# A change to a kernel

A Trainium2 kernel in raw Bass for eight cores. Each change is traced through the code before it is run; then its result is given, and at the end why.

## The inputs

From the reference program:

~~~python
kernel_name = 'mk_seq_preln_d2_jaxref_r8_fe4e90'
~~~

The reference program's inputs, by name, type and shape, before any split over the cores:

~~~text
L0_attn_hidden_states: float32 [4, 512, 256]
L0_attn_Wq: float32 [256, 2048]
L0_attn_Wk: float32 [256, 2048]
L0_attn_Wv: float32 [256, 2048]
L0_attn_conv_q: float32 [2048, 4]
L0_attn_conv_k: float32 [2048, 4]
L0_attn_conv_v: float32 [2048, 4]
L0_attn_Wf1: float32 [256, 128]
L0_attn_Wf2: float32 [128, 128]
L0_attn_Wb: float32 [256, 16]
L0_attn_A_log: float32 [16]
L0_attn_dt_bias: float32 [128]
L0_attn_Wg: float32 [256, 2048]
L0_attn_bg: float32 [2048]
L0_attn_norm_w: float32 [128]
L0_attn_Wo: float32 [2048, 256]
L0_ffn_router_w: float32 [256, 8]
L0_ffn_gate_w: float32 [8, 256, 256]
L0_ffn_up_w: float32 [8, 256, 256]
L0_ffn_down_w: float32 [8, 256, 256]
L0_ffn_shared_gate_w: float32 [256, 256]
L0_ffn_shared_up_w: float32 [256, 256]
L0_ffn_shared_down_w: float32 [256, 256]
L1_attn_Wq: float32 [256, 256]
L1_attn_bq: float32 [256]
L1_attn_Wk: float32 [256, 256]
L1_attn_bk: float32 [256]
L1_attn_Wv: float32 [256, 256]
L1_attn_bv: float32 [256]
L1_attn_Wo: float32 [256, 256]
L1_attn_bo: float32 [256]
L1_attn_slopes: float32 [16]
L1_ffn_positions: int32 [2, 128]
L1_ffn_ln1_w: float32 [256]
L1_ffn_ln2_w: float32 [256]
L1_ffn_q_w: float32 [3072, 256]
L1_ffn_kv_w: float32 [4160, 256]
L1_ffn_o_w: float32 [256, 2048]
L1_ffn_gate_w: float32 [16, 256]
L1_ffn_w1: float32 [16, 352, 256]
L1_ffn_w2: float32 [16, 256, 176]
L1_ffn_sh_gu_w: float32 [704, 256]
L1_ffn_sh_down_w: float32 [256, 352]
~~~

## The kernel

This version passes the check below. Parts that the changes do not touch are left out, as marked.

~~~python
from contextlib import ExitStack
import numpy as np
from concourse import mybir
P = 128
F32 = mybir.dt.float32
BF16 = mybir.dt.bfloat16
I32 = mybir.dt.int32
ALU = mybir.AluOpType
ACT = mybir.ActivationFunctionType
AX_X = mybir.AxisListType.X
B, T, D = 4, 512, 256
CORES = 8
PAIR = CORES // B
TPB = T // P
# ... lines 15 to 18 left out
H = 16
BANK = 512
DH = 128
NG = 8
TAPS = 4
LEVELS = 7
HALF = P // 2
SMALL = 5
NEAR = 1 << SMALL
NEARS = P // NEAR
SLOTS = 4
GROUPS = H // SLOTS
CELLS = SLOTS * TPB
# ... lines 32 to 35 left out
SLOT = 32
# ... lines 37 to 44 left out
    def sem(name):
        return ctx.enter_context(nc.semaphore(name))
# ... lines 47 to 51 left out
        sb, ps, sem = pools(nc, ctx)
# ... lines 53 to 64 left out
def norm_block(nc, tag, X, XT, ident, eps, rms_weight=None, kept=None, rows_out=None, rms_eps=None,
# ... lines 66 to 68 left out
    with ExitStack() as ctx:
        sb, ps, sem = pools(nc, ctx)
# ... lines 71 to 74 left out
        scale = sb(tag + "scale", [P, tiles])
# ... lines 76 to 78 left out
        if kept is not None:
            scale, shift = kept
# ... lines 81 to 90 left out
        w_loaded = sem(tag + "w_loaded")
# ... lines 92 to 100 left out
        def _(dve):
# ... lines 102 to 133 left out
            if rms:
                dve.wait_ge(w_loaded, 16)
# ... lines 136 to 152 left out
        def _(act):
# ... lines 154 to 157 left out
            for t in range(tiles):
                nc.scalar.activation(xn[t][:, :], X[:, t, :], ACT.Identity, bias=f_shift[:, t:t + 1],
                                     scale=f_scale[:, t:t + 1]).then_inc(xn_ready, 1)
# ... lines 161 to 172 left out
        sb, ps, sem = pools(nc, ctx)
# ... lines 174 to 188 left out
class DeltaWeights:
    CONSTS = 4
    def __init__(self, nc, ctx, w, consts):
        sb, ps, sem = pools(nc, ctx)
        self.W = sb("W", [P, 4, KC, SLOTS * DH])
        self.bg = sb("bg", [P, SLOTS * DH])
        self.cw = sb("cw", [P, 3, H, TAPS])
        self.nw = sb("nw", [P, 1])
        self.mask = sb("mask", [P, SMALL, NEAR // 2])
# ... lines 198 to 207 stand in the diff
        src = self.w["L0_attn_Wg"].rearrange("(c p) n -> p c n", p=P)
        eng.dma_start(self.W[:, 3, :, :], src[:, :, group_columns(grp)]).then_inc(self.g_loaded, 16)
        eng.dma_start(self.bg[:, :], self.w["L0_attn_bg"].rearrange("(a n) -> a n", a=1)[:, group_columns(grp)]
# ... lines 211 to 217 stand in the diff
        self.load_gate(eng, 0)
def group_columns(grp):
    return slice(grp * SLOTS * DH, (grp + 1) * SLOTS * DH)
class Units:
    def __init__(self, tiles, written, order):
        self.tiles, self.written = tiles, written
        self.place = {x: n for n, (x, _) in enumerate(order)}
        self.taken = [t for _, t in order]
    def tile(self, x):
        return self.tiles[self.place[x] % len(self.tiles)]
# ... lines 228 to 230 left out
    def full(self, x):
        return self.written, self.place[x] + 1
def delta_block(nc, X, XT, beta, ident, decay_dram, w, dw, gw):
# ... lines 234 to 239 stand in the diff
        W, cw, nw, bg = gw.W, gw.cw, gw.nw, gw.bg
        mask, near_eye = gw.mask, gw.near_eye
        wo = sb("wo", [P, SLOTS, D])
        vkq = [sb(nm, [P, WIDE]) for nm in ("VT", "KT", "QT")]
# ... lines 244 to 246 left out
        ktm = sb("ktm", [P, CELLS, DH])
# ... lines 248 to 250 left out
        Bc = [sb(f"Bc{l}", [P, CELLS, NEAR]) for l in range(SMALL)]
        Qd = sb("Qd", [P, CELLS, P])
        LL = sb("LL", [P, SMALL, CELLS, NEAR])
        Aqc = sb("Aqc", [P, CELLS, NEAR])
        Tc = LL[:, SMALL - 1, :, :]
        Rc = sb("Rc", [P, CELLS, NEAR])
# ... lines 257 to 260 left out
        R = sb("R", [P, CELLS, P])
        Aqk = sb("Aqk", [P, CELLS, P])
        S = [sb(f"S{j}", [P, SLOTS, DH]) for j in range(2)]
# ... lines 264 to 287 left out
        bankT = ps("bankT", [P, BANK])
        bankZ = ps("bankZ", [P, BANK])
# ... lines 290 to 295 stand in the diff
        d_b_mm = sem("d_b_mm")
        d_z = sem("d_z")
# ... lines 298 to 305 left out
        const_set, zero_set = sem("const_set"), sem("zero_set")
# ... lines 307 to 312 left out
        squared = sem("squared")
        scaled, q_scaled, q_last = sem("scaled"), sem("q_scaled"), sem("q_last")
        norm_ready = sem("norm_ready")
        bv_ready, ktm_ready = sem("bv_ready"), sem("ktm_ready")
        diag_ready, pairs_ready, b_ready = sem("diag_ready"), sem("pairs_ready"), sem("b_ready")
        b_turned, b_scaled, pairs_taken = sem("b_turned"), sem("b_scaled"), sem("pairs_taken")
        L_taken, p_taken = sem("L_taken"), sem("p_taken")
        near_pairs_ready, far_pairs_ready = sem("near_pairs_ready"), sem("far_pairs_ready")
        join_y_ready, far_y_ready = sem("join_y_ready"), sem("far_y_ready")
        Q_turned, R_ready = sem("Q_turned"), sem("R_ready")
        aqk_spread, tm_spread, R_spread = sem("aqk_spread"), sem("tm_spread"), sem("R_spread")
        Q_spread, R_cleared = sem("Q_spread"), sem("R_cleared")
# ... lines 325 to 336 left out
        def p_units():
# ... lines 338 to 342 left out
            for g in range(GROUPS):
                more = g < GROUPS - 1
# ... lines 345 to 349 left out
                order += [(("kt", g, b), (ktm_ready, SLOTS * g + b + 1)) for b in range(SLOTS)]
                for c in range(TPB):
                    if more:
# ... lines 353 to 355 left out
                    if more and c >= 2:
                        order += [out(g, c - 2)]
                if not more:
                    order += [out(g, c) for c in range(TPB - 2)]
            return order + [out(GROUPS - 1, TPB - 2), out(GROUPS - 1, TPB - 1)]
        def q_units():
# ... lines 362 to 369 stand in the diff
        def product(g, l, h, q):
            return ("p", g, l, h, q), (p_taken, 4 * (SMALL * g + l) + 2 * h + q + 1)
# ... lines 372 to 388 left out
        def t_units():
            order = []
            for g in range(GROUPS):
                order += [(("norm", g, m), (squared, 2 * SLOTS * g + m + 1)) for m in range(0, 2 * SLOTS, 2)]
# ... lines 393 to 397 left out
        def z_units():
            def turn(g, c):
# ... lines 400 to 408 stand in the diff
        PU = Units(bankP, P_written, p_units())
        QU = Units(bankQ, Q_written, q_units())
        YU = Units([bankY], Y_written, y_units())
        DU = Units([bankD], D_written, d_units())
# ... lines 413 to 416 left out
        lev = slots[8:8 + LEVELS]
# ... lines 418 to 425 left out
        def flat(ap):
            return ap.rearrange("p a b -> p (a b)")
        def near(j):
            return slice(NEAR * j, NEAR * (j + 1))
# ... lines 430 to 449 left out
        def _(sp):
# ... lines 451 to 453 left out
            sp.wait_ge(lev_ready, LEVELS + 1)
            sp.dma_start(decay_dram[LEVELS], pref).then_inc(lev_stored, 16)
            sp.dma_start(decay_dram[LEVELS + 1], suf).then_inc(lev_stored, 16)
            sp.wait_ge(lev_stored, 16 * (LEVELS + 2))
            def body(grp, more):
                def load_decay(k):
                    if k >= 2:
                        sp.wait_ge(scaled, NL * grp + k - 2 + 1)
                        sp.wait_ge(q_scaled, LEVELS * grp + k - 2 + 1)
                    elif grp and k == 0:
                        sp.wait_ge(*PU.full(("kt", grp - 1, SLOTS - 1)))
                    elif grp:
                        sp.wait_ge(q_last, grp)
                    for b in range(SLOTS):
# ... lines 468 to 480 stand in the diff
                             ).then_inc(wo_loaded, 16)
                for k in range(LEVELS, NL):
                    load_decay(k)
                if more:
                    sp.wait_ge(gate_added, TPB * (grp + 1))
                    gw.load_gate(sp, grp + 1)
            groups(body)
        @block.gpsimd
        def _(pool):
# ... lines 490 to 518 left out
            def scale(k, grp):
                d = dec[:, k % 2, :]
                pool.wait_ge(dec_loaded[k % 2], loads_of(grp, k))
                if k < LEVELS:
                    if k >= 2:
                        pool.wait_ge(*QU.full(("pairs", grp, k - 2)))
                    elif grp and k:
                        pool.wait_ge(*DU.full(("o", grp - 1, TPB - 1)))
                    elif grp:
                        pool.wait_ge(*QU.full(("far", grp - 1, SLOTS - 1)))
                    by_head(KQ[k % 2][:, 0, :], KT[:, :], d).then_inc(scaled, 1)
                elif k == LEVELS:
                    pool.wait_ge(*QU.full(("near", grp, 1)))
                    nc.gpsimd.tensor_copy(pend[:, :], d.rearrange("p (t n) -> p t n", n=P)[:, :, P - 1])
                    by_head(KQP[:, 0, :], KT[:, :], d).then_inc(scaled, 1)
                    by_head(KQP[:, 1, :], QT[:, :], d).then_inc(q_last, 1)
                else:
                    by_head(d, KT[:, :], d).then_inc(scaled, 1)
            def norms(which, grp):
                pool.wait_ge(squared, 2 * SLOTS * grp + SLOTS * (which + 1))
# ... lines 539 to 551 left out
            def scale_y(c, grp):
# ... lines 553 to 556 left out
                                        ALU.mult).then_inc(ysc_ready, 1)
                pool.wait_ge(ysc_ready, TPB * grp + c + 1)
                nc.gpsimd.tensor_tensor(y1[c % 2][:, :, :], y1[c % 2][:, :, :],
                                        yscale[:, c, :].unsqueeze(2).broadcast_to([P, SLOTS, DH]),
                                        ALU.mult).then_inc(y_scaled, 1)
            pool.wait_ge(silu_done, 2 * SLOTS)
            scale(0, 0)
            def body(grp, more):
# ... lines 565 to 578 stand in the diff
                    if more and c >= TPB - 2:
                        pool.wait_ge(silu_done, PRE * (grp + 1) + 2 * SLOTS)
                        scale(c - (TPB - 2), grp + 1)
            groups(body)
        @block.scalar
        def _(act):
            act.wait_ge(const_loaded, 16 * gw.CONSTS)
            def tap(n, g):
                k, b = divmod(n, SLOTS)
                x = ("proj", g, n)
                act.wait_ge(*PU.full(x))
                nc.scalar.activation(vkq[k][:, b * T:(b + 1) * T], PU.tile(x)[:, :], ACT.Copy,
                                     scale=cw[:, k, SLOTS * g + b, TAPS - 1:TAPS]).then_inc(tap_done, 1)
# ... lines 592 to 595 left out
                nc.scalar.activation(v, v, ACT.Silu).then_inc(silu_done, 1)
            act.wait_ge(d_f_mm, 1)
# ... lines 598 to 604 stand in the diff
            act.wait_ge(d_act, 1)
            nc.scalar.activation(u, lg, ACT.Exp, scale=-1.0).then_inc(d_act, 1)
# ... lines 607 to 610 left out
            nc.scalar.activation(pref, z, ACT.Exp, scale=nrate[:, 0:1]).then_inc(d_act, 1)
# ... lines 612 to 620 left out
            act.wait_ge(zero_set, 4)
            def take_y(grp, c):
                x = ("turn", grp, c)
                act.wait_ge(*ZU.full(x))
                if c >= 2:
                    act.wait_ge(*PU.full(("out", grp, c - 2)))
                nc.scalar.activation(flat(yT[c % 2][:, :, :]), bankZ[:, :], ACT.Copy,
                                     scale=nw[:, 0:1]).then_inc(yT_ready, 1)
            def body(grp, more):
                def squares(m):
                    units = norm_units(m)
                    x = ("norm", grp, m)
                    act.wait_ge(*units.full(x))
                    for i in range(4):
                        v = units.tile(x)[:, i * P:(i + 1) * P]
                        last = nc.scalar.activation(v, v, ACT.Square, accum_out=sq[:, 4 * m + i:4 * m + i + 1])
                    last.then_inc(squared, 1)
# ... lines 638 to 641 left out
                def spread_q(l, h):
                    act.wait_ge(Q_turned, 2 * (SMALL * grp + l) + h + 1)
# ... lines 644 to 656 stand in the diff
                    i = slice(EIGHT * h, EIGHT * (h + 1))
                    bank = QU.tile(x)[:, :].rearrange("p (i w n) -> p w i n", i=EIGHT, w=2)
                    nc.scalar.activation(B5[:, i, :], bank[:, 0], ACT.Copy)
                    nc.scalar.activation(Aqk[near(0), i, near(1)], bank[near(0), 1], ACT.Copy)
                    nc.scalar.activation(Aqk[near(2), i, near(3)], bank[near(2), 1], ACT.Copy
                                         ).then_inc(near_pairs_ready, 1)
                def take_far(b):
                    x = ("far", grp, b)
                    act.wait_ge(*QU.full(x))
                    i = slice(TPB * b, TPB * (b + 1))
                    bank = QU.tile(x)[LOWER, :].rearrange("p (i w n) -> p w i n", i=TPB, w=2)
                    nc.scalar.activation(BY[LOWER, i, :], bank[:, 0], ACT.Copy)
# ... lines 669 to 725 stand in the diff
                        tap(early - 1, grp + 1)
                    act.wait_ge(*TU.full(("u", grp, c)))
                    nc.scalar.activation(flat(U[:, :, :]), bankT[:, :], ACT.Copy,
                                         scale=-1.0 if c else 1.0).then_inc(U_ready, 1)
                    if more:
# ... lines 731 to 753 left out
        def _(pe):
            def mm(out, lhsT, rhs, first=True, last=True):
                return nc.tensor.matmul(out, lhsT, rhs, start=first, stop=last)
            def project_part(n, g, c):
                k, b = divmod(n, SLOTS)
                x = ("proj", g, n)
                if c == 0:
                    pe.wait_ge(*PU.free(x))
# ... lines 762 to 773 left out
            def y_out(grp, c):
                x = ("out", grp, c)
                pe.wait_ge(yT_ready, TPB * grp + c + 1)
                pe.wait_ge(*PU.free(x))
                for b in range(SLOTS):
                    last = mm(PU.tile(x)[:, 0:D], yT[c % 2][:, b, :], wo[:, b, :], b == 0, b == SLOTS - 1)
                last.then_inc(P_written, 1)
            pe.wait_ge(dw.loaded, 16 * dw.LOADS)
# ... lines 782 to 788 stand in the diff
            project(1, 0)
            for t in range(TPB):
                for c in range(KC):
                    last = mm(acc_b[:, t, :], XT[:, c, t * P:(t + 1) * P], dw.wb[:, c, :], c == 0, c == KC - 1)
# ... lines 793 to 795 left out
            pe.wait_ge(zero_set, 4)
            pe.wait_ge(const_loaded, 16 * gw.CONSTS)
            pe.wait_ge(d_act, 5)
            def body(grp, more):
                def gates(b, c):
                    units = gate_units(b)
                    x = ("gate", grp, b)
                    if c == 0:
                        pe.wait_ge(*units.free(x))
                    last = mm(units.tile(x)[:, :], XT[:, c, b * P:(b + 1) * P], W[:, 3, c, :], c == 0, c == KC - 1)
                    if c == KC - 1:
                        last.then_inc(units.written, 1)
                def norm(m):
                    which, b = divmod(m, SLOTS)
                    units = norm_units(m)
                    x = ("norm", grp, m)
                    pe.wait_ge(silu_done, PRE * grp + SLOTS * (1 + which) + b + 1)
                    pe.wait_ge(*units.free(x))
                    for i in range(4):
                        t = 4 * b + i
                        last = nc.tensor.transpose(units.tile(x)[:, i * P:(i + 1) * P],
                                                   (KT, QT)[which][:, t * P:(t + 1) * P], ident[:, :])
                    last.then_inc(units.written, 1)
                def turn_values(b):
                    x = ("vt", grp, b)
                    pe.wait_ge(*PU.free(x))
# ... lines 822 to 828 left out
                def diagonal():
                    x = ("diag", grp)
                    pe.wait_ge(silu_done, PRE * (grp + 1))
                    pe.wait_ge(*QU.free(x))
                    for t in range(CELLS):
                        for j in range(NEARS):
                            last = mm(QU.tile(x)[near(j), t * NEAR:(t + 1) * NEAR], KT[:, tokens(t, j)],
                                      QT[:, tokens(t, j)])
                    last.then_inc(Q_written, 1)
                def pairs(l, b):
                    x = ("pairs", grp, l)
                    s = 1 << l
                    if b == 0:
                        pe.wait_ge(scaled, NL * grp + l + 1)
                        pe.wait_ge(q_scaled, LEVELS * grp + l + 1)
                        pe.wait_ge(*QU.free(x))
                    for t in range(TPB * b, TPB * (b + 1)):
                        for j in range(NEARS):
                            out = QU.tile(x)[near(j), t * NEAR:(t + 1) * NEAR]
                            kq = KQ[l % 2][:, :, tokens(t, j)]
                            last = mm(out.rearrange("p (w n s) -> p w n s", w=2, s=s), kq[:, 0, :],
# ... lines 850 to 855 stand in the diff
                    pe.wait_ge(q_scaled, LEVELS * grp + SMALL + 1)
                    pe.wait_ge(*QU.free(x))
                    for i in range(EIGHT):
                        t = EIGHT * h + i
                        for rows_ in (LOWER, UPPER):
                            of = t * P + rows_.start
                            out = QU.tile(x)[rows_, i * HALF:(i + 1) * HALF]
                            last = mm(out.rearrange("p (w n) -> p w n", w=2), KQ[SMALL % 2][:, 0, of:of + HALF],
                                      KQ[SMALL % 2][:, :, of + NEAR:of + HALF])
                    last.then_inc(Q_written, 1)
                def far_pairs(b):
                    x = ("far", grp, b)
                    pe.wait_ge(scaled, NL * grp + LEVELS)
                    pe.wait_ge(q_scaled, LEVELS * (grp + 1))
                    pe.wait_ge(*QU.free(x))
                    for i in range(TPB):
                        of = (TPB * b + i) * P
                        out = QU.tile(x)[LOWER, i * P:(i + 1) * P]
                        last = mm(out.rearrange("p (w n) -> p w n", w=2), KQ[0][:, 0, of:of + HALF],
                                  KQ[0][:, :, of + HALF:of + P])
                    last.then_inc(Q_written, 1)
                def eliminate(l, h):
# ... lines 878 to 882 left out
                    levels = slice(l, SMALL) if l else slice(0, SMALL - 1)
                    wide = NEAR * (levels.stop - levels.start)
                    for q in range(2):
                        x, units = ("p", grp, l, h, q), product_units(h)[q]
# ... lines 887 to 892 stand in the diff
                                          LL[:, levels, t, :])
                        last.then_inc(units.written, 1)
                def join_a():
                    pe.wait_ge(near_pairs_ready, 2 * (grp + 1))
                    pe.wait_ge(p_taken, 4 * SMALL * (grp + 1))
                    pe.wait_ge(*YU.free(("join", grp)))
                    for t in range(CELLS):
                        for j in (0, 2):
                            last = mm(bankY[near(j + 1), t * NEAR:(t + 1) * NEAR], B5[near(j), t, :], Tc[near(j), t, :])
                    last.then_inc(Y_written, 1)
                def join_b():
                    pe.wait_ge(join_y_ready, grp + 1)
                    pe.wait_ge(R_ready, grp + 1)
                    pe.wait_ge(*DU.free(("join", grp)))
# ... lines 907 to 924 left out
                def far_b(h):
                    pe.wait_ge(far_y_ready, 2 * grp + h + 1)
                    pe.wait_ge(R_spread, grp + 1)
                    pe.wait_ge(r_joined, grp + 1)
                    pe.wait_ge(*TU.free(("far", grp, h)))
                    for i in range(EIGHT):
                        t = EIGHT * h + i
                        last = mm(bankT[LOWER, i * HALF:(i + 1) * HALF], BY[UPPER, t, :], R[UPPER, t, UPPER])
                    last.then_inc(T_written, 1)
                def turn_keys(b):
                    x = ("kt", grp, b)
                    pe.wait_ge(scaled, NL * grp + LEVELS + 1)
                    pe.wait_ge(*PU.free(x))
                    for i in range(4):
                        t = 4 * b + i
                        last = nc.tensor.transpose(PU.tile(x)[:, i * P:(i + 1) * P], dec[:, 0, t * P:(t + 1) * P],
                                                   ident[:, :])
                    last.then_inc(P_written, 1)
# ... lines 943 to 995 stand in the diff
                        pe.wait_ge(scaled, NL * (grp + 1))
                    if c:
                        pe.wait_ge(S_ready, (TPB - 1) * grp + c)
                        pe.wait_ge(*YU.free(("y", grp, c)))
                        for b in range(SLOTS):
                            last = mm(bankY[:, b * P:(b + 1) * P], KQP[:, 0, tok[b]], S[(c - 1) % 2][:, b, :])
                        last.then_inc(Y_written, 1)
                        if more:
                            project(SLOTS + 2 * c - 1, grp + 1)
                    if not more and c >= 2:
                        y_turn(grp, c - 2)
                    if not more and c >= 3:
# ... lines 1008 to 1020 left out
                    if c < TPB - 1:
                        x = ("s", grp, c)
                        pe.wait_ge(*QU.free(x))
                        pe.wait_ge(ktm_ready, SLOTS * (grp + 1))
# ... lines 1025 to 1027 left out
                    pe.wait_ge(*DU.free(("o", grp, c)))
                    if c == 0:
                        pe.wait_ge(aqk_spread, grp + 1)
# ... lines 1031 to 1050 left out
        def _(dve):
            for l in range(SMALL):
                nc.vector.memset(Bc[l][:, :, :], 0.0)
            nc.vector.memset(Aqc[:, :, :], 0.0).then_inc(diag_ready, 1)
            nc.vector.memset(Qd[:, :, :], 0.0).then_inc(zero_set, 1)
            nc.vector.memset(R[:, :, :], 0.0).then_inc(zero_set, 1)
            nc.vector.memset(Aqk[:, :, :], 0.0).then_inc(zero_set, 1)
            nc.vector.memset(Tm[:, :, :], 0.0).then_inc(zero_set, 1)
            dve.wait_ge(const_loaded, 16 * gw.CONSTS)
# ... lines 1060 to 1073 left out
            def add_out(grp, c):
                x = ("out", grp, c)
                dve.wait_ge(*PU.full(x))
# ... lines 1077 to 1105 left out
            def body(grp, more):
                dve.wait_ge(g_loaded, 32 * (grp + 1))
                def add_gates(b):
                    units = gate_units(b)
                    x = ("gate", grp, b)
                    dve.wait_ge(*units.full(x))
                    nc.vector.tensor_tensor(chunk_of(gate[:, :, :], b), cells(units.tile(x)[:, :], DH),
                                            cells(bg[:, :], DH), ALU.add).then_inc(gate_added, 1)
                def scale_q(k):
                    dve.wait_ge(dec_loaded[k % 2], loads_of(grp, k))
                    dve.wait_ge(silu_done, PRE * (grp + 1))
                    if k >= 2:
                        dve.wait_ge(*QU.full(("pairs", grp, k - 2)))
                    elif grp and k:
                        dve.wait_ge(*DU.full(("o", grp - 1, TPB - 1)))
                    elif grp:
                        dve.wait_ge(*QU.full(("far", grp - 1, SLOTS - 1)))
                    s = 1 << k
                    nc.vector.tensor_tensor(up(KQ[k % 2][:, 1, :], s), up(QT[:, :], s), up(dec[:, k % 2, :], s),
                                            ALU.mult).then_inc(q_scaled, 1)
                def take_values(b):
                    x = ("vt", grp, b)
                    dve.wait_ge(*PU.full(x))
# ... lines 1129 to 1131 left out
                def take_diagonal():
                    dve.wait_ge(*QU.full(("diag", grp)))
                    dve.wait_ge(pairs_ready, SMALL * (grp + 1))
                    eye = near_eye[:, :].unsqueeze(1).broadcast_to([P, CELLS, NEAR])
                    nc.vector.copy_predicated(Aqc[:, :, :], eye.bitcast(I32),
                                              cells(QU.tile(("diag", grp))[:, :], NEAR)).then_inc(diag_ready, 1)
                def take_pairs(l):
# ... lines 1139 to 1142 left out
                    dve.wait_ge(*QU.full(x))
                    dve.wait_ge(pairs_taken, k)
                    dve.wait_ge(diag_ready, grp + 1)
# ... lines 1146 to 1148 left out
                    nc.vector.copy_predicated(upper(Aqc[:, :, :], s), own.bitcast(I32), sides[:, 1]
                                              ).then_inc(pairs_ready, 1)
                    dve.wait_ge(b_ready, k + 1)
                    dve.wait_ge(pairs_ready, k + 1)
                    nc.vector.transpose(bank[:, :], flat(Bc[l][:, :, :])).then_inc(b_turned, 1)
# ... lines 1154 to 1156 left out
                    scale = cc[:, :].unsqueeze(2).broadcast_to([P, CELLS, NEAR])
# ... lines 1158 to 1164 left out
                    nc.vector.transpose(flat(Rc[:, :, :]), bank[:, :]).then_inc(Q_turned, 2)
                    nc.vector.tensor_tensor(Tc, near_eye[:, :].unsqueeze(1).broadcast_to([P, CELLS, NEAR]),
                                            cells(bank[:, :], NEAR), ALU.subtract).then_inc(pairs_taken, 1)
                def subtract(l, h, q, levels, width):
                    units = product_units(h)[q]
# ... lines 1170 to 1175 left out
                def take_products(l, h):
# ... lines 1177 to 1179 left out
                    for q in range(2):
                        dve.wait_ge(*product_units(h)[q].full(("p", grp, l, h, q)))
# ... lines 1182 to 1185 left out
                    if l < SMALL - 1:
                        dve.wait_ge(L_taken, 4 * ((SMALL - 1) * grp + l) + 2 * (h + 1))
                        nc.vector.transpose(flat(Rc[:, eight(h), :]), flat(LL[:, l, eight(h), :])).then_inc(Q_turned, 1)
                        for q in range(2):
                            subtract(l, h, q, slice(l + 1, last), width).then_inc(p_taken, 1)
# ... lines 1191 to 1196 stand in the diff
                                            cc[:, :].unsqueeze(2).broadcast_to([P, CELLS, NEAR]),
                                            ALU.mult).then_inc(join_y_ready, 1)
                if grp:
# ... lines 1200 to 1202 left out
                if grp:
                    scale_q(0)
                add_gates(1)
                if grp:
                    add_out(grp - 1, TPB - 2)
                    scale_q(1)
                if grp:
                    add_out(grp - 1, TPB - 1)
# ... lines 1211 to 1240 stand in the diff
                    nc.vector.tensor_tensor(BY[UPPER, i, :], cells(bankY[UPPER, :], HALF),
                                            cc[UPPER, i].unsqueeze(2).broadcast_to([HALF, EIGHT, HALF]),
# ... lines 1243 to 1245 left out
                for c in range(TPB):
                    if c:
                        dve.wait_ge(*YU.full(("y", grp, c)))
# ... lines 1249 to 1261 left out
                    if c < TPB - 1:
                        x = ("s", grp, c)
                        bank = QU.tile(x)
                        dve.wait_ge(*QU.full(x))
                        if c == 0:
                            nc.vector.tensor_copy(flat(S[0][:, :, :]), bank[:, :]).then_inc(S_ready, 1)
# ... lines 1268 to 1277 left out
                    dve.wait_ge(*DU.full(("o", grp, c)))
                    if c >= 2:
                        dve.wait_ge(*ZU.full(("turn", grp, c - 2)))
# ... lines 1281 to 1293 left out
        sb, ps, sem = pools(nc, ctx)
# ... lines 1295 to 1373 left out
        sb, ps, sem = pools(nc, ctx)
# ... lines 1375 to 1389 left out
def experts_block(nc, tag, X, XT, shared, router, ew, ident, kept=None, rows=None, prefetch=None, store=None):
# ... lines 1391 to 1399 left out
    with ExitStack() as ctx:
        sb, ps, sem = pools(nc, ctx)
# ... lines 1402 to 1409 left out
        if scored:
            xn = [sb(f"{tag}xn{t}", [P, D]) for t in range(tiles)]
            scale, shift = (sb(tag + x, [P, tiles]) for x in ("scale", "shift"))
# ... lines 1413 to 1487 left out
        def _(act):
            router.squash(act)
            if scored:
                act.wait_ge(scale_ready, 1)
                for t in range(tiles):
                    nc.scalar.activation(xn[t][:, :], X[:, t, :], ACT.Identity, bias=shift[:, t:t + 1],
                                         scale=scale[:, t:t + 1]).then_inc(xn_ready, 1)
            for n in range(FC * experts):
# ... lines 1496 to 1500 left out
                src = bank_u[f][HALF:HALF + q, 0:tokens] if small and f else bank_g[f][0:q, 0:tokens]
# ... lines 1502 to 1566 left out
        sb, ps, sem = pools(nc, ctx)
# ... lines 1568 to 1577 left out
        for dst, src in ((self.wq[:, :, :], w["L1_attn_WqT"].rearrange(chunks, p=P)),
                         (self.bq[:, :], w["L1_attn_bq"]), (self.bk[:, :], w["L1_attn_bk"]),
                         (self.wk[:, :, :], w["L1_attn_WkT"].rearrange(chunks, p=P)),
                         (self.wv[:, :, :], w["L1_attn_WvT"].rearrange(chunks, p=P)),
                         (self.bv[:, :], rows(w["L1_attn_bv"]))):
            eng.dma_start(dst, src).then_inc(self.projections, 16)
        for dst, src in ((self.dist[:, :], self.consts["dist"]), (self.slopes[:, :], rows(w["L1_attn_slopes"])),
                         (self.bo[:, :], rows(w["L1_attn_bo"]))):
            eng.dma_start(dst, src).then_inc(self.table, 16)
        eng.dma_start(self.wo[:, :, :], w["L1_attn_WoT"].rearrange(chunks, p=P)).then_inc(self.rest, 16)
def alibi_block(nc, X, XT, ident, qk_dram, aw, prefetch):
    SPLIT = (((0, (0, 1, 2)), (3, (0, 1, 2)), (6, (0, 1))), ((0, (0, 0, 0)), (3, (1, 1, 1)), (6, (2, 2))))
    HG = P // DA
# ... lines 1591 to 1598 left out
    R = 6
# ... lines 1600 to 1609 left out
    with ExitStack() as ctx:
        sb, ps, sem = pools(nc, ctx)
# ... lines 1612 to 1623 left out
        oraw, wide = whole[0:2], whole[2]
# ... lines 1625 to 1676 left out
        def _(sp):
            for g in range(QG):
# ... lines 1679 to 1683 left out
                for heads, which in [(slice(g * HG + a, g * HG + b), which) for a, b in AHEAD for which in range(2)]:
                    sp.wait_ge(stored[2 * g + which], 16)
                    for slot, part in [(first + i, part) for first, parts_of in SPLIT[which]
                                       for i, part in enumerate(parts_of)]:
                        src = qk_dram[which, g, part].rearrange("(d h) n -> d h n", h=HG)
                        src = src[:, heads.start - g * HG:heads.stop - g * HG, :].rearrange("d h n -> d (h n)")
# ... lines 1690 to 1896 left out
        sb, ps, sem = pools(nc, ctx)
        self.w, self.consts = w, consts
        self.W = [sb(f"l_W{j}", [P, 3, KC, SLOTS * NOPE]) for j in range(self.BUFFERS)]
# ... lines 1900 to 1903 left out
        self.w_loaded = [sem(f"l_w_loaded{j}") for j in range(self.BUFFERS)]
# ... lines 1905 to 1907 left out
        for k, (nm, first) in enumerate((("q_wT", 0), ("kv_wT", 0), ("kv_wT", H * NOPE))):
# ... lines 1909 to 1919 left out
        for grp in range(1, self.BUFFERS):
            self.load(eng, grp)
def latent_block(nc, X, HID, XT, X_own, HID_own, ident, lw, prefetch):
# ... lines 1923 to 1938 left out
    with ExitStack() as ctx:
        sb, ps, sem = pools(nc, ctx)
        W, wo, pick, mask = lw.W, lw.wo, lw.pick, lw.mask
        mask_loaded, pick_loaded, w_loaded, wo_loaded = lw.mask_loaded, lw.pick_loaded, lw.w_loaded, lw.wo_loaded
# ... lines 1943 to 2154 left out
def network(nc, w, consts, decay_dram, qk_dram, out):
    with ExitStack() as ctx:
        sb, ps, sem = pools(nc, ctx)
# ... lines 2158 to 2161 left out
        with ExitStack() as part:
            beta = part.enter_context(nc.sbuf_tensor("beta", [P, H, TPB], F32))
            with ExitStack() as first:
                dw = DecayWeights(nc, first, w)
                gw = DeltaWeights(nc, first, w, consts)
# ... lines 2167 to 2173 left out
        with ExitStack() as part:
            ew = ExpertWeights(nc, part, "e0_", w["L0_ffn_gate_up"], w["L0_ffn_down"])
            kept = [part.enter_context(nc.sbuf_tensor("kept_" + x, [P, TPB], F32)) for x in ("scale", "shift")]
# ... lines 2177 to 2202 left out
def constants(half):
    p = np.arange(P)
    level = np.zeros((P, SMALL, NEAR // 2), np.float32)
# ... lines 2206 to 2231 left out
def layouts(x):
# ... lines 2233 to 2254 left out
    wide = np.zeros((H, SLOT, D), x["L1_attn_Wo"].dtype)
# ... lines 2256 to 2267 left out
def kernel(**inputs):
# ... lines 2269 to 2275 left out
    for core in range(CORES):
# ... lines 2277 to 2286 left out
    qk_dram = nc.dram_tensor("qk_parts", (2, 2, 3, P, T), BF16, kind="Internal").ap()
# ... lines 2288 to 2291 left out
    for core in range(CORES):
# ... lines 2293 to 2296 left out
~~~

## The check

Each version is built for the chip and then run in the instruction-level simulator with its race detector on. The run must end, and the outputs must be finite and agree with the reference within bounds. A version can fail by a data race, a semaphore race, a deadlock, NaN or inf, wrong values, a read of memory that it has not written, or a refusal by the build. The simulator fills memory that was never written with NaN and refuses most reads of bytes that still belong to an earlier tile.

## Change 1, to the kernel above

~~~diff
--- before.py
+++ after.py
@@ -198,10 +198,14 @@
         self.near_eye = sb("near_eye", [P, NEAR])
         self.const_loaded = sem("const_loaded")
         self.w_loaded = sem("a_w_loaded")
+        self.v_loaded = sem("a_v_loaded")
         self.g_loaded = sem("g_loaded")
         self.w, self.consts = w, consts
-    def load_vkq(self, eng, grp):
-        for k, nm in enumerate(("Wv", "Wk", "Wq")):
+    def load_v(self, eng, grp):
+        src = self.w["L0_attn_Wv"].rearrange("(c p) n -> p c n", p=P)
+        eng.dma_start(self.W[:, 0, :, :], src[:, :, group_columns(grp)]).then_inc(self.v_loaded, 16)
+    def load_kq(self, eng, grp):
+        for k, nm in ((1, "Wk"), (2, "Wq")):
             src = self.w["L0_attn_" + nm].rearrange("(c p) n -> p c n", p=P)
             eng.dma_start(self.W[:, k, :, :], src[:, :, group_columns(grp)]).then_inc(self.w_loaded, 16)
     def load_gate(self, eng, grp):
@@ -211,7 +215,8 @@
                       .broadcast_to([P, SLOTS * DH])).then_inc(self.g_loaded, 16)
     def load_first(self, eng):
         eng.dma_start(self.cw[:, :, :, :], self.w["L0_attn_conv"]).then_inc(self.const_loaded, 16)
-        self.load_vkq(eng, 0)
+        self.load_v(eng, 0)
+        self.load_kq(eng, 0)
         eng.dma_start(self.mask[:, :, :], self.consts["level_mask"]).then_inc(self.const_loaded, 16)
         eng.dma_start(self.near_eye[:, :], self.consts["near_eye"]).then_inc(self.const_loaded, 16)
         eng.dma_start(self.nw[:, :], self.w["L0_attn_norm_w"].unsqueeze(1)).then_inc(self.const_loaded, 16)
@@ -234,6 +239,7 @@
     PRE = 3 * SLOTS
     NL = LEVELS + 2
     LOWER, UPPER = slice(0, HALF), slice(HALF, P)
+    WHOLE = 3
     EIGHT = CELLS // 2
     with ExitStack() as ctx:
         sb, ps, sem = pools(nc, ctx)
@@ -290,6 +296,7 @@
         P_written, Q_written, Y_written = sem("P_written"), sem("Q_written"), sem("Y_written")
         D_written, T_written, Z_written = sem("D_written"), sem("T_written"), sem("Z_written")
         const_loaded, w_loaded, g_loaded = gw.const_loaded, gw.w_loaded, gw.g_loaded
+        v_loaded = gw.v_loaded
         d_f_mm = sem("d_f_mm")
         d_f_sb = sem("d_f_sb")
         d_g_mm = sem("d_g_mm")
@@ -362,8 +369,8 @@
             order = []
             for g in range(GROUPS):
                 order += [(("pairs", g, l), (pairs_taken, SMALL * g + l + 1)) for l in range(SMALL)]
+                order += [(("near", g, h), (near_pairs_ready, 2 * g + h + 1)) for h in range(2)]
                 order += [(("diag", g), (diag_ready, g + 2))]
-                order += [(("near", g, h), (near_pairs_ready, 2 * g + h + 1)) for h in range(2)]
                 order += [(("far", g, b), (far_pairs_ready, SLOTS * g + b + 1)) for b in range(SLOTS)]
                 order += [(("s", g, c), (S_ready, (TPB - 1) * g + c + 1)) for c in range(TPB - 1)]
             return order
@@ -400,9 +407,10 @@
                 return ("turn", g, c), (yT_ready, TPB * g + c + 1)
             order = []
             for g in range(GROUPS):
+                order += [(("norm", g, 1), (squared, 2 * SLOTS * g + 2))]
                 if g:
                     order += [turn(g - 1, TPB - 1)]
-                order += [(("norm", g, m), (squared, 2 * SLOTS * g + m + 1)) for m in range(1, 2 * SLOTS, 2)]
+                order += [(("norm", g, m), (squared, 2 * SLOTS * g + m + 1)) for m in range(3, 2 * SLOTS, 2)]
                 order += [product(g, l, 1, 1) for l in range(SMALL)]
                 order += [turn(g, c) for c in range(TPB - 1)]
             return order + [turn(GROUPS - 1, TPB - 1)]
@@ -468,13 +476,15 @@
                         head = SLOTS * grp + b
                         src = decay_dram[k][head * NG:(head + 1) * NG, :].unsqueeze(0).broadcast_to([P // NG, NG, T])
                         sp.dma_start(dec[:, k % 2, b * T:(b + 1) * T], src).then_inc(dec_loaded[k % 2], 16)
-                for k in range(SMALL):
+                for k in range(SMALL - 1):
                     load_decay(k)
                 sp.wait_ge(*PU.full(("proj", grp, PRE - 1)))
                 if more:
-                    gw.load_vkq(sp, grp + 1)
-                for k in range(SMALL, LEVELS):
+                    gw.load_v(sp, grp + 1)
+                for k in range(SMALL - 1, LEVELS):
                     load_decay(k)
+                if more:
+                    gw.load_kq(sp, grp + 1)
                 if grp:
                     sp.wait_ge(*PU.full(("out", grp - 1, TPB - 1)))
                 sp.dma_start(wo[:, :, :], w["L0_attn_Wo"][group_columns(grp), :].rearrange("(b p) n -> p b n", p=P)
@@ -565,14 +575,14 @@
                 norms(0, grp)
                 if grp == 0:
                     scale(1, grp)
-                else:
+                for k in range(2, LEVELS):
+                    scale(k, grp)
+                if grp:
                     pool.wait_ge(*TU.full(("u", grp - 1, TPB - 1)))
                     nc.gpsimd.memset(R[:, :, :], 0.0).then_inc(R_cleared, 1)
-                scale(2, grp)
-                scale(3, grp)
+                scale(LEVELS + 1, grp)
+                scale(LEVELS, grp)
                 norms(1, grp)
-                for k in (*range(4, LEVELS), LEVELS + 1, LEVELS):
-                    scale(k, grp)
                 pool.wait_ge(norm_ready, 2 * (grp + 1))
                 for c in range(TPB):
                     scale_y(c, grp)
@@ -598,7 +608,7 @@
             nc.scalar.activation(FT, acc_f[:, :], ACT.Copy).then_inc(d_f_sb, 1)
             act.wait_ge(dw.loaded, 16 * dw.LOADS)
             nc.scalar.activation(rate[:, :], dw.alog[:, :], ACT.Exp).then_inc(rate_ready, 1)
-            act.wait_ge(w_loaded, 48)
+            act.wait_ge(v_loaded, 16)
             tap(0, 0)
             act.wait_ge(d_z, 1)
             nc.scalar.activation(lg, z, ACT.Abs).then_inc(d_act, 1)
@@ -644,13 +654,6 @@
                     for j in range(NEARS):
                         last = nc.scalar.activation(Qd[near(j), eight(h), near(j)], Rc[near(j), eight(h), :], ACT.Copy)
                     last.then_inc(Q_spread, 1)
-                def spread_r():
-                    act.wait_ge(R_ready, grp + 1)
-                    if grp:
-                        act.wait_ge(R_cleared, grp)
-                    for j in range(NEARS):
-                        last = nc.scalar.activation(R[near(j), :, near(j)], Rc[near(j), :, :], ACT.Copy)
-                    last.then_inc(R_spread, 1)
                 def take_near(h):
                     x = ("near", grp, h)
                     act.wait_ge(*QU.full(x))
@@ -669,57 +672,58 @@
                     nc.scalar.activation(Aqk[LOWER, i, UPPER], bank[:, 1], ACT.Copy).then_inc(far_pairs_ready, 1)
                 if grp:
                     tap(PRE - 1, grp)
+                squares(0)
+                if grp:
                     silu(PRE - 1, grp)
-                for m in range(2 * SLOTS):
+                squares(1)
+                if grp:
+                    take_y(grp - 1, TPB - 1)
+                for m in range(2, 2 * SLOTS):
                     squares(m)
-                    if grp and m == 0:
-                        take_y(grp - 1, TPB - 1)
                 for b in range(TPB):
                     silu_gates(b)
                 for h in range(2):
                     spread_q(0, h)
-                take_near(0)
-                take_near(1)
                 for l in range(1, SMALL):
                     spread_q(l, 0)
                     if more:
-                        if l == 1:
-                            act.wait_ge(w_loaded, 48 * (grp + 2))
                         tap(l - 1, grp + 1)
                     spread_q(l, 1)
+                    if l == 1:
+                        take_near(0)
+                        take_near(1)
+                    elif l > 2:
+                        take_far(2 * (l - 3))
+                        take_far(2 * (l - 3) + 1)
                     if more and l > 1:
                         silu(l - 2, grp + 1)
-                act.wait_ge(diag_ready, grp + 2)
-                for j in range(NEARS):
-                    last = nc.scalar.activation(Aqk[near(j), :, near(j)], Aqc[near(j), :, :], ACT.Copy)
-                last.then_inc(aqk_spread, 1)
-                take_far(0)
                 act.wait_ge(p_taken, 4 * SMALL * (grp + 1))
                 nc.scalar.activation(Tm[near(0), :, near(0)], Tc[near(0), :, :], ACT.Copy)
                 nc.scalar.activation(Tm[near(1), :, near(1)], Tc[near(1), :, :], ACT.Copy).then_inc(tm_spread, 1)
-                take_far(1)
-                spread_r()
+                def take_keys(b):
+                    x = ("kt", grp, b)
+                    act.wait_ge(*PU.full(x))
+                    nc.scalar.activation(flat(ktm[:, 4 * b:4 * b + 4, :]), PU.tile(x)[:, :], ACT.Copy
+                                         ).then_inc(ktm_ready, 1)
+                take_keys(0)
+                take_keys(1)
                 act.wait_ge(*DU.full(("join", grp)))
                 nc.scalar.activation(Tm[near(1), :, near(0)], cells(bankD[near(1), :], NEAR), ACT.Copy,
                                      scale=-1.0).then_inc(tm_joined, 1)
                 act.wait_ge(*TU.full(("join", grp)))
+                act.wait_ge(R_spread, grp + 1)
                 for j in (0, 2):
                     last = nc.scalar.activation(R[near(j), :, near(j + 1)], cells(bankT[near(j), :], NEAR), ACT.Copy,
                                                 scale=-1.0)
                 last.then_inc(r_joined, 1)
-                take_far(2)
-                take_far(3)
                 if more:
                     silu(SLOTS - 1, grp + 1)
+                take_keys(2)
+                take_keys(3)
                 for h in range(2):
                     act.wait_ge(*TU.full(("far", grp, h)))
                     nc.scalar.activation(R[LOWER, EIGHT * h:EIGHT * (h + 1), UPPER], cells(bankT[LOWER, :], HALF),
                                          ACT.Copy, scale=-1.0).then_inc(r_whole, 1)
-                for b in range(SLOTS):
-                    x = ("kt", grp, b)
-                    act.wait_ge(*PU.full(x))
-                    nc.scalar.activation(flat(ktm[:, 4 * b:4 * b + 4, :]), PU.tile(x)[:, :], ACT.Copy
-                                         ).then_inc(ktm_ready, 1)
                 for c in range(TPB):
                     early = SLOTS + 2 * c
                     if more and c:
@@ -782,7 +786,8 @@
             for c in range(KC):
                 last = mm(acc_f[:, :], dw.wf1[:, c, :], XT[:, c, :], c == 0, c == KC - 1)
             last.then_inc(d_f_mm, 1)
-            pe.wait_ge(w_loaded, 48)
+            pe.wait_ge(v_loaded, 16)
+            pe.wait_ge(w_loaded, 32)
             project(0, 0)
             pe.wait_ge(d_f_sb, 1)
             mm(acc_g[:, :], dw.wf2[:, :], FT).then_inc(d_g_mm, 1)
@@ -850,6 +855,9 @@
                                       kq.rearrange("p w (n two s) -> p w n two s", two=2, s=s)[:, :, :, 1, :])
                     if b == SLOTS - 1:
                         last.then_inc(Q_written, 1)
+                def level(l):
+                    for b in range(SLOTS):
+                        pairs(l, b)
                 def near_pairs(h):
                     x = ("near", grp, h)
                     pe.wait_ge(scaled, NL * grp + SMALL + 1)
@@ -887,6 +895,10 @@
                         pe.wait_ge(*units.free(x))
                         for i in range(TPB):
                             t = EIGHT * h + TPB * q + i
+                            if l < WHOLE:
+                                out = units.tile(x)[:, i * wide:(i + 1) * wide]
+                                last = mm(out.rearrange("p (w n) -> p w n", n=NEAR), Qd[:, t, :], LL[:, levels, t, :])
+                                continue
                             for j in range(NEARS):
                                 out = units.tile(x)[near(j), i * wide:(i + 1) * wide]
                                 last = mm(out.rearrange("p (w n) -> p w n", n=NEAR), Qd[:, t, near(j)],
@@ -943,53 +955,61 @@
                 if grp:
                     project(PRE - 1, grp)
                 pe.wait_ge(g_loaded, 32 * (grp + 1))
+                norm(0)
+                norm(1)
                 gates(0, 0)
                 gates(0, 1)
-                norm(0)
-                gates(1, 0)
-                gates(1, 1)
+                norm(2)
                 if grp:
                     y_out(grp - 1, TPB - 2)
                     y_turn(grp - 1, TPB - 1)
-                norm(1)
-                norm(2)
+                gates(1, 0)
+                gates(1, 1)
+                norm(3)
                 if grp:
                     y_out(grp - 1, TPB - 1)
-                norm(3)
-                for m in range(SLOTS, 2 * SLOTS):
-                    norm(m)
-                for l in range(SMALL):
-                    for b in range(SLOTS):
-                        pairs(l, b)
-                    if l < 2:
-                        gates(2 + l, 0)
-                        gates(2 + l, 1)
-                    elif l < SLOTS:
+                level(0)
+                norm(4)
+                level(1)
+                norm(5)
+                norm(6)
+                for b in range(2, TPB):
+                    gates(b, 0)
+                    gates(b, 1)
+                norm(7)
+                for l in range(2, SMALL):
+                    level(l)
+                    if l < SLOTS:
                         turn_values(2 * (l - 2))
                         turn_values(2 * (l - 2) + 1)
-                diagonal()
-                near_pairs(0)
-                near_pairs(1)
                 if more:
-                    pe.wait_ge(w_loaded, 48 * (grp + 2))
+                    pe.wait_ge(v_loaded, 16 * (grp + 2))
                 for l in range(SMALL):
                     eliminate(l, 0)
                     eliminate(l, 1)
                     if more and l < SLOTS:
                         project(l, grp + 1)
-                far_pairs(0)
-                far_pairs(1)
+                    if l == 0:
+                        near_pairs(0)
+                        near_pairs(1)
+                    elif l == 1:
+                        diagonal()
+                    elif l < SLOTS:
+                        far_pairs(2 * (l - 2))
+                        far_pairs(2 * (l - 2) + 1)
                 join_a()
+                turn_keys(0)
+                turn_keys(1)
                 join_b()
-                far_pairs(2)
-                far_pairs(3)
+                turn_keys(2)
+                turn_keys(3)
                 far_a(0)
                 far_a(1)
                 far_b(0)
                 far_b(1)
-                for b in range(SLOTS):
-                    turn_keys(b)
                 pe.wait_ge(wo_loaded, 16 * (grp + 1))
+                if more:
+                    pe.wait_ge(w_loaded, 32 * (grp + 2))
                 for c in range(TPB):
                     tok = [slice((b * TPB + c) * P, (b * TPB + c + 1) * P) for b in range(SLOTS)]
                     if c == 1:
@@ -1191,6 +1211,19 @@
                 def turn_inverse():
                     dve.wait_ge(p_taken, 4 * SMALL * (grp + 1))
                     nc.vector.transpose(flat(Rc[:, :, :]), flat(Tc)).then_inc(R_ready, 1)
+                def spread_r():
+                    dve.wait_ge(R_ready, grp + 1)
+                    if grp:
+                        dve.wait_ge(R_cleared, grp)
+                    for j in range(NEARS):
+                        last = nc.vector.tensor_copy(R[near(j), :, near(j)], Rc[near(j), :, :])
+                    last.then_inc(R_spread, 1)
+                def spread_aqk():
+                    dve.wait_ge(diag_ready, grp + 2)
+                    dve.wait_ge(pairs_ready, SMALL * (grp + 1))
+                    for j in range(NEARS):
+                        last = nc.vector.tensor_copy(Aqk[near(j), :, near(j)], Aqc[near(j), :, :])
+                    last.then_inc(aqk_spread, 1)
                 def take_join():
                     dve.wait_ge(*YU.full(("join", grp)))
                     nc.vector.tensor_tensor(Ysb[:, :, :], cells(bankY[:, :], NEAR),
@@ -1211,30 +1244,33 @@
                 if not grp:
                     scale_q(0)
                     scale_q(1)
+                scale_q(2)
                 take_pairs(0)
+                scale_q(3)
+                take_pairs(1)
                 add_gates(2)
-                scale_q(2)
-                take_pairs(1)
                 add_gates(3)
-                scale_q(3)
+                scale_q(4)
                 take_pairs(2)
                 take_values(0)
                 take_values(1)
-                scale_q(4)
                 take_pairs(3)
                 take_values(2)
                 take_values(3)
                 scale_q(5)
                 take_pairs(4)
                 scale_q(6)
-                take_diagonal()
                 for l in range(SMALL):
                     for h in range(2):
                         take_products(l, h)
                     if more and l:
                         conv(l - 1, grp + 1)
+                    if l == 1:
+                        take_diagonal()
                 turn_inverse()
                 take_join()
+                spread_r()
+                spread_aqk()
                 for h in range(2):
                     dve.wait_ge(*YU.full(("far", grp, h)))
                     i = slice(EIGHT * h, EIGHT * (h + 1))
~~~

### Trace

1. Hunks in order.
- DeltaWeights: `load_vkq` splits into `load_v` (W[:,0], new `a_v_loaded`, 16 per group) and `load_kq` (W[:,1], W[:,2], `w_loaded`, 32 per group). `load_first` calls both.
- delta_block: `WHOLE = 3` and the `v_loaded` alias.
- q_units: near 0 and 1 move before diag. z_units: norm 1 moves before turn(g-1,3).
- SP: decays 0..3, then V, then decays 4..6, then K and Q.
- Pool: scales 2..6, memset of R, scale 8, scale 7, then norms(1).
- Act: `spread_r` and the Aqc spread leave. squares, take_near, take_far and take_keys move, and a wait on `R_spread` is added.
- PE: waits on `v_loaded` and `w_loaded`, 128-wide products for l<3, new order of norms, gates, levels, near, diagonal, far and keys.
- DVE: gains `spread_r` and `spread_aqk`; scale_q, gates and take_diagonal move.

2. Weight counts. At start PE waits `v_loaded` 16 and `w_loaded` 32, which is one and two DMAs of 16. In group 0, `v_loaded, 16 * (grp + 2)` is 32, met by the load for group 1. `w_loaded, 32 * (grp + 2)` is 64, also met by the load for group 1. In group 2 the values are 64 and 128, for group 3. The last group has no `more` and neither load nor wait. Can a later load fill an earlier wait? The next load_v and load_kq follow `sp.wait_ge(*PU.full(("proj", grp, PRE - 1)))`, and PE issues that projection after both waits of that group. Increments from two groups are never in flight together on one semaphore.

3. Readers of W. `project(l, grp + 1)` for l = 0..3 has k = 0, so it reads only W[:,0], after the `v_loaded` wait. In the c loop n starts at SLOTS = 4 and reads W[:,1] or W[:,2], after the `w_loaded` wait. Overwriting is safe, since proj 11 of the group is the last read of all three. Act's removed wait guarded no Act read of W: tap reads PSUM after `PU.full(x)` and cw after const_loaded.

4. SP progress. load_decay(3) needs scaled and q_scaled of k=1; load_decay(4) needs k=2, and neither waits on new weights. load_kq follows decay 6, which needs k=4 scaled on both engines. PE's pairs that feed those scales come before either weight wait, so no cycle forms there.

5. Pool counts. The increment order stays k = 0..6, 8, 7. far_pairs waits 9g+7 (k=6), turn_keys 9g+8 (k=8), c==1 waits 9(g+1). These match. Scale 8 needs decay 8, which needs k=6 on both engines; Pool does k=6 before the memset. Scale 7 waits near 1, issued after eliminate(0), which does not need scale 7. The body of norms and some waiters on norm_ready are left out; the printed `norm_ready, 2 * (grp + 1)` is before scale_y, after norms(1). sq is rewritten by the next group's squares only after Act's take_y chain reaches past scale_y, hence past norms(1).

6. R. Pool clears it after `TU.full(("u", grp - 1, TPB - 1))`, one `R_cleared` per group from 1, and DVE waits `R_cleared, grp`: 1, 2, 3. DVE copies Rc diagonals after `R_ready, grp + 1`. Could Act write R before the clear? `act.wait_ge(R_spread, grp + 1)` stands before its first write, and R_spread follows R_cleared. far_b waits R_spread and r_joined. The copies are SBUF to SBUF with equal start quadrants and one input each, so they are legal on VectorE.

7. Z order. PE issues norm 0, norm 1, gates 0, norm 2, turn(g-1,3), gates 1, norm 3. ZU says norm 1, turn, norm 3, 5, 7: equal. Act does squares 0, silu 11, squares 1, take_y, squares 2. turn needs squared 8g+2 from squares 1; norm 3 needs yT_ready from take_y. Does squares(0) before silu(11) block? norm(0) needs silu_done 12g+5, already reached. No cycle.

8. Gates swap against y_out. If gates used PU, y_out(g-1,2) before gates(1) would disagree with an unchanged p_units. The body of gate_units and lines 338 to 349 are left out, so this stays open on the page; Z and T do not show gates in their printed parts either.

9. Q order. PE: pairs 0..4, near 0, near 1 (after eliminate 0), diag (after eliminate 1), far 0,1 (after 2), far 2,3 (after 3). This equals q_units. Taking two banks as the tightest plausible case, diag needs near 0 taken: Act does that after spread_q(1,1), needing only take_products(0,1). far 1 needs diag taken: DVE does it after take_products(1,·) and conv(0), which needs tap(0), already issued on Act. far 2 needs far 0 taken, after spread_q(3,1), which needs eliminate(2). All of these precede.

10. DVE early part. `scale_q(2)` before `take_pairs(0)` waits only full of pairs 0, not taken. `scale_q(3)` before take_pairs(1) waits pairs 1 full; level(1) follows norm(4), needing squares only. `scale_q(4)` comes after add_gates(2) and (3), whose PE gates follow norm(6); then level(2) needs pairs 0 taken at most, which is done. In group 0, scale(1) on Pool needs norms(0), squared 4, from norms 0..3, all before level(0). No loop closes.

11. Wide products. l=0: levels 0..3, width 128, four cells, 512 fp32, one bank. l=2: 96 × 4 = 384. Qd[:,t,:] is [128,128] as stationary operand, and each output quadrant comes from the same 32 columns, over the same 128 partitions, as in the 32-column form, so it gets what that form gave. Every matmul starts its own group, nothing accumulates; the Trainium skill (PSUM page) says first_mm clears bits, not data, so earlier cells in the bank stay.

12. Aqc and Aqk. spread_aqk waits diag_ready g+2 and pairs_ready 5(g+1). Aqk's earlier readers are PE's o products; scale_q(1) on DVE waits `DU.full(("o", grp - 1, TPB - 1))` before the next overwrite. PE's o waits `aqk_spread, grp + 1`. Next group's writes to Aqc are on DVE, after its own read; DVE's waits on `DU.full(("o", grp, c))` put them in order, since PE issues the o products after its wait on `aqk_spread, grp + 1`.

13. Keys. turn_keys(0) and (1) precede join_b; Act takes 0 and 1 before waiting join. turn_keys(2) and (3) need at most those two taken, and taps 2 and 3 precede turn_keys 0 and 1. Act takes 2 and 3 after r_joined, while PE issued them before far_a. ktm's old readers precede kt in PE order, and `PU.full(x)` is waited.

14. Earlier take_far writes BY[LOWER], and take_near writes B5; the declarations of both are left out, so aliasing is undecided. diagonal's later read of KT and QT still precedes the c loop in PE order, where project begins to feed KT's next taps.

15. Nothing printed fails. The riskiest new access is the DVE write of R's diagonals beside the moved Pool clear; `dve.wait_ge(R_cleared, grp)` and Act's `R_spread` wait close it. The residue is the hidden unit lists and aliases. The forecast is that the version passes.

Verdict before the run: it passes the check (chance of passing: 77 in 100).

### Result

The version passed the check. It also gave the right result on a Trainium2 chip.

## Why change 1 passed

A near version failed with a data race:

~~~text
RaceCondition: Serialization hazard (Pool instruction with Q7 core 2 reading SBUF partitions 32-47 then Pool instruction with Q7 core 0 reading SBUF partitions 32-47): the earlier instruction is Pool instruction #71 and engine Pool is only synchronized with Pool instructions through #67 when the current instruction issues; two Q7 cores both reading, or both writing, the same 16 SBUF partitions at the same time can corrupt data and hang the Pool engine (seen on trn2 hardware). Make the Pool engine wait for the earlier instruction's completion before it issues the current one.
Earlier instruction:
[cut]
~~~

From that version to this one:

~~~diff
--- before.py
+++ after.py
@@ -570,5 +570,4 @@
                                         yscale[:, c, :].unsqueeze(2).broadcast_to([P, SLOTS, DH]),
                                         ALU.mult).then_inc(y_scaled, 1)
-            pool.wait_ge(zero_set, 4)
             pool.wait_ge(silu_done, 2 * SLOTS)
             scale(0, 0)
@@ -583,11 +582,4 @@
                     nc.gpsimd.memset(R[:, :, :], 0.0).then_inc(R_cleared, 1)
                 scale(LEVELS + 1, grp)
-                pool.wait_ge(diag_ready, grp + 2)
-                pool.wait_ge(pairs_ready, SMALL * (grp + 1))
-                if grp:
-                    pool.wait_ge(*DU.full(("o", grp - 1, TPB - 1)))
-                for j in range(NEARS):
-                    last = nc.gpsimd.tensor_copy(Aqk[near(j), :, near(j)], Aqc[near(j), :, :])
-                last.then_inc(aqk_spread, 1)
                 scale(LEVELS, grp)
                 norms(1, grp)
@@ -1227,4 +1219,10 @@
                         last = nc.vector.tensor_copy(R[near(j), :, near(j)], Rc[near(j), :, :])
                     last.then_inc(R_spread, 1)
+                def spread_aqk():
+                    dve.wait_ge(diag_ready, grp + 2)
+                    dve.wait_ge(pairs_ready, SMALL * (grp + 1))
+                    for j in range(NEARS):
+                        last = nc.vector.tensor_copy(Aqk[near(j), :, near(j)], Aqc[near(j), :, :])
+                    last.then_inc(aqk_spread, 1)
                 def take_join():
                     dve.wait_ge(*YU.full(("join", grp)))
@@ -1273,4 +1271,5 @@
                 take_join()
                 spread_r()
+                spread_aqk()
                 for h in range(2):
                     dve.wait_ge(*YU.full(("far", grp, h)))
~~~

The place where this change could most easily break is the copy of Aqc's four diagonal blocks into Aqk. Here it is `nc.vector.tensor_copy(Aqk[near(j), :, near(j)], Aqc[near(j), :, :])` on DVE, in `spread_aqk`. `dve.wait_ge(diag_ready, grp + 2)` and `dve.wait_ge(pairs_ready, SMALL * (grp + 1))` put it after Aqc is complete, and PE waits `aqk_spread, grp + 1`.

The near version issued the same four copies on Pool, right after `scale(LEVELS + 1, grp)`. Pool's cores count from an operand's start partition. The scale takes whole tiles, start 0, so core 2 handles partitions 32-47; the copy with j = 1 starts at 32, so core 0 handles those. The message gives exactly that: core 2, then core 0, both reading 32-47. As printed, it names #71 without its source line. The later instruction is the j = 1 copy, since no other of the lines that differ starts at partition 32. #71 starts at partition 0 and is most likely that scale; the fault is the same for any earlier start-0 instruction that also reads partitions 32-47 and that Pool has not waited for.

The waits before the copies cover DVE and PE work and, from the message, leave Pool synchronized only through #67; none asks for the count that the scale adds to `scaled`. The deciding rule is in the message; the skill page on GPSIMD says likewise that consecutive Pool instructions are no barrier between cores. The printed Pool work around this point (the scales and `memset(R[:, :, :], 0.0)`) starts at partition 0, so each core stays on its own partitions.

The trace in hindsight. The forecast was right. Steps 9, 11 and 12 carry most of it: the Q order, the widths of 512 and 384 columns, and the `diag_ready`, `pairs_ready` and `aqk_spread` counts all recount.

Step 12 counts the waits around the Aqk copy, but no step asks what its engine must respect; step 15 ranks R's diagonals as the riskiest access, whereas the near run failed on the Aqk copies. Step 6 checks VectorE legality only for R.

Step 8 stayed open on left-out unit lists, step 14 on left-out declarations, step 5 on the body of `norms`, and step 9 assumed two Q banks. The pass settles these doubts for this version.

To carry over. When block copies starting at partitions 32, 64 or 96 change engine, check whether the new engine is Pool: beside a start-0 Pool instruction that covers the same partitions, both reading or both writing, they put different Q7 cores on the same 16 partitions, so Pool first needs a wait for the earlier instruction's completion or an explicit drain.
